# A change to a kernel

A Trainium2 kernel in raw Bass for eight cores. Each change is traced through the code before it is run; then its result is given, and at the end why.

## The inputs

From the reference program:

~~~python
kernel_name = 'mk_seq_preln_d2_jaxref_r8_b1bc8b'
~~~

The reference program's inputs, by name, type and shape, before any split over the cores:

~~~text
L0_attn_x: float32 [8, 256, 128]
L0_attn_Wqkv: float32 [128, 384]
L0_attn_Wproj: float32 [128, 128]
L0_attn_cascade_w: float32 [15]
L0_ffn_w1_w: float32 [512, 128]
L0_ffn_w1_s: float32 [512]
L0_ffn_w2_w: float32 [512, 128]
L0_ffn_w2_s: float32 [512]
L0_ffn_h1_w: float32 [512, 512]
L0_ffn_h1_s: float32 [512]
L0_ffn_h2_w: float32 [512, 512]
L0_ffn_h2_s: float32 [512]
L0_ffn_w3_w: float32 [128, 512]
L0_ffn_w3_s: float32 [128]
L1_attn_W_q: float32 [128, 128]
L1_attn_W_k: float32 [128, 128]
L1_attn_W_v: float32 [128, 128]
L1_attn_W_o: float32 [128, 128]
L1_attn_R: float32 [8, 16]
L1_ffn_gate_w: float32 [128, 8]
L1_ffn_gate_b: float32 [8]
L1_ffn_w1: float32 [8, 128, 512]
L1_ffn_w3: float32 [8, 128, 512]
L1_ffn_w2: float32 [8, 512, 128]
~~~

## The kernel

This version passes the check below. Parts that the changes do not touch are left out, as marked.

~~~python
from contextlib import ExitStack
import numpy as np
import concourse.bass as bass
from concourse import mybir
ALU = mybir.AluOpType
ACT = mybir.ActivationFunctionType
F32 = mybir.dt.float32
BF16 = mybir.dt.bfloat16
I32 = mybir.dt.int32
AX = mybir.AxisListType
P = 128
NCORES, T, D = 8, 256, 128
TB = T // P
BANK = 512
H, HD = 16, 8
HID = 512
HT = HID // P
C, CP = 25, 32
TOP = 32
BITS = 16
ITERS = 10
HG = 4
NG = H // HG
# ... lines 24 to 31 left out
QK_AT = (CP, 2 * CP, 0, 0)
# ... lines 33 to 43 left out
class LayerNorm:
    def __init__(self, nc, r, turn, tp, idle, summed=None):
        self.nc, self.r, self.turn, self.tp, self.idle, self.summed = nc, r, turn, tp, idle, summed
        self.rows = [r.x[:, tb, :] if summed is None else summed[:, tb, 0:D] for tb in range(TB)]
    def vector(self, dve):
        nc, r, turn, sems = self.nc, self.r, self.turn, self.r.norm_sems
        twice, inverse, guess, deviation, root = (r.norm_small[:, i, :] for i in range(5))
        for tb in range(TB):
# ... lines 52 to 56 left out
        for tb in range(TB):
# ... lines 58 to 62 left out
        nc.vector.reciprocal(inverse, twice).then_inc(sems.inverted, 1)
        dve.wait_ge(sems.rooted, turn + 1)
        nc.vector.reciprocal(guess, deviation).then_inc(sems.guessed, 1)
        dve.wait_ge(sems.inverted, turn + 1)
        dve.wait_ge(sems.guessed, turn + 1)
        for tb in range(TB):
            nc.vector.tensor_scalar(root[:, tb:tb + 1], deviation[:, tb:tb + 1], inverse[:, tb:tb + 1], guess[:, tb:tb + 1],
                                    ALU.mult, ALU.add).then_inc(sems.refined, 1)
        for tb in range(TB):
# ... lines 72 to 80 left out
        for tb in range(TB):
            pe.wait_ge(sems.normed, TB * turn + tb + 1)
            nc.tensor.transpose(self.tp[:, tb, 0:P], r.xn[:, tb, :], r.ident[:]).then_inc(sems.turned, 1)
    def scalar(self, act):
# ... lines 85 to 88 left out
        nc.scalar.activation(r.norm_small[:, 3, :], r.norm_moments[:, :, 1], ACT.Sqrt, bias=r.eps[:, 0:1], scale=4.0).then_inc(sems.rooted, 1)
        nc.scalar.activation(r.norm_early[:, 1, :], r.eps[:], (ACT.Exp, ACT.Silu, ACT.Exp, ACT.Silu)[turn])
        if self.summed is not None:
            for tb in range(TB):
                act.wait_ge(sems.normed, TB * turn + tb + 1)
                nc.scalar.activation(r.x[:, tb, :], self.rows[tb], ACT.Copy)
        act.wait_ge(sems.turned, TB * turn + 1)
        nc.scalar.activation(r.xnT[:, 0:P], self.tp[:, 0, 0:P], ACT.Copy)
# ... lines 97 to 126 left out
def project_rotated(nc, r):
    with ExitStack() as ctx:
        def sem(name):
            return ctx.enter_context(nc.semaphore(f"p0_{name}"))
# ... lines 131 to 138 left out
        def _(pe):
# ... lines 140 to 144 left out
            for tb in range(TB):
                last = nc.tensor.matmul(pv[:, tb * D:(tb + 1) * D], r.xnT[:, tb * P:(tb + 1) * P], r.wqkv0[:, 2 * D:3 * D],
# ... lines 147 to 166 left out
        def _(act):
            act.wait_ge(values_ready, 1)
            nc.scalar.activation(r.v0[:].rearrange("p t d -> p (t d)"), pv[:, 0:TB * D], ACT.Copy)
def cascade_attention(nc, r, a):
    with ExitStack() as ctx:
        def sb(name, shape, dt=F32):
            return ctx.enter_context(nc.sbuf_tensor(f"ca_{name}", shape, dt))
        def sem(name):
            return ctx.enter_context(nc.semaphore(f"ca_{name}"))
# ... lines 176 to 187 left out
        attn = sb("attn", [P, TB, D])
        attnT = sb("attnT", [P, TB, P])
        ps = ctx.enter_context(nc.psum_tensor("ca_ps", [P, 2, BANK], F32))
        pb = ctx.enter_context(nc.psum_tensor("ca_pb", [P, BANK], F32))
        pt = ctx.enter_context(nc.psum_tensor("ca_pt", [P, 2, BANK], F32))
        po = ctx.enter_context(nc.psum_tensor("ca_po", [P, TB, H, HD], F32))
        pf = ctx.enter_context(nc.psum_tensor("ca_pf", [P, TB, BANK], F32))
        (scored, scores_copied, bias_ready, maxed, exped, inverted, mixed, turned, probT_copied, weighed,
         all_inverted, normed, attn_turned, attnT_copied) = (sem(n) for n in (
             "scored scores_copied bias_ready maxed exped inverted mixed turned probT_copied weighed "
             "all_inverted normed attn_turned attnT_copied").split())
        block = ctx.enter_context(nc.Block())
        norm = LayerNorm(nc, r, 1, pt, pb[:], pf)
        @block.sync
        def _(sp):
            load_rest(sp, r, a)
        @block.gpsimd
        def _(pool):
            mask_queries(nc, pool, r, EARLY, H)
# ... lines 207 to 213 stand in the diff
            pool.wait_ge(r.stacks_cleared, 3)
            nc.gpsimd.memset(r.v32[:, :, :, HD:HD + 1], 1.0)
            pool.wait_ge(r.ff_w_loaded, 16 * 10)
            nc.gpsimd.tensor_tensor(r.w3T[:], r.w3T[:], r.s3[:].unsqueeze(1).broadcast_to((P, HT, D)), ALU.mult)
        @block.tensor
        def _(pe):
            def score(h):
                pe.wait_ge(r.masked, h + 1)
                if h >= 2:
                    pe.wait_ge(scores_copied, h - 1)
                for tb in range(TB):
                    mine = slice(AT[tb].stop - P, AT[tb].stop)
                    nc.tensor.matmul(ps[:, h % 2, AT[tb]], r.queries[:, h, tb * P:(tb + 1) * P], r.kT[:, 0:KEYS[tb]],
                                     start=True, stop=False, skip_group_check=True)
                    last = nc.tensor.matmul(ps[:, h % 2, mine], r.ident_b[:], r.causal[:], start=False, stop=True,
                                            skip_group_check=True)
                last.then_inc(scored, 1)
            def bias(h):
                for n, tb in enumerate(ORDER):
                    pe.wait_ge(mixed, TB * (h - 1) + n + 1)
                    last = nc.tensor.matmul(pb[:, 0:KEYS[tb]], mix[:, (h - 1) % 2, tb:tb + 1].broadcast_to((P, P)),
                                            prob[:, (h - 1) % 2, AT[tb]], start=(n == 0), stop=(n == TB - 1),
                                            skip_group_check=True)
# ... lines 237 to 244 left out
            def weigh(h):
                pe.wait_ge(probT_copied, h + 1)
                own = slice(h * HD, (h + 1) * HD)
                nc.tensor.matmul(po[:, 0, h, :], probT[:, h % 2, 0:P], r.v0[:, 0, own], start=True, stop=True,
                                 skip_group_check=True)
                nc.tensor.matmul(po[:, 1, h, :], probT[:, h % 2, P:2 * P], r.v0[:, 0, own], start=True, stop=False,
                                 skip_group_check=True)
                nc.tensor.matmul(po[:, 1, h, :], probT[:, h % 2, 2 * P:3 * P], r.v0[:, 1, own], start=False, stop=True,
                                 skip_group_check=True).then_inc(weighed, 1)
# ... lines 254 to 270 left out
            for tb in range(TB):
                nc.tensor.matmul(pf[:, tb, 0:D], r.ident[:], r.x[:, tb, :], start=True, stop=False)
# ... lines 273 to 275 left out
            for tb in range(TB):
                pe.wait_ge(attnT_copied, tb + 1)
                nc.tensor.matmul(pf[:, tb, 0:D], attnT[:, tb, :], r.wo0[:], start=False, stop=True).then_inc(r.x_made, 1)
            norm.tensor(pe)
        @block.scalar
        def _(act):
            def copy_scores(h):
# ... lines 283 to 285 left out
                nc.scalar.activation(scores[:, h % 2, :], ps[:, h % 2, 0:P + T], ACT.Copy, scale=-1.0).then_inc(scores_copied, 1)
            def exps(h):
                for n, tb in enumerate(ORDER):
# ... lines 289 to 291 left out
                    nc.scalar.activation(prob[:, h % 2, AT[tb]], biased[:, h % 2, AT[tb]], ACT.Exp, scale=-1.0,
# ... lines 293 to 299 left out
            nc.scalar.activation(attnT[:, 0, :], pt[:, 0, 0:P], ACT.Copy).then_inc(attnT_copied, 1)
            norm.scalar(act)
        @block.vector
        def _(dve):
            def peak(h):
# ... lines 305 to 307 left out
                for tb in ORDER:
                    if h:
                        nc.vector.tensor_tensor_reduce(biased[:, h % 2, AT[tb]], scores[:, h % 2, AT[tb]], pb[:, 0:KEYS[tb]],
                                                       op0=ALU.add, op1=ALU.min, scale=1.0, scalar=2 * BIG,
# ... lines 312 to 315 left out
            def mixing(h):
                for n, tb in enumerate(ORDER):
                    dve.wait_ge(exped, TB * h + n + 1)
                    nc.vector.reciprocal(rden[:, h % 2, tb:tb + 1], den[:, tb, h:h + 1]).then_inc(inverted, 1)
                    dve.wait_ge(inverted, TB * h + n + 1)
# ... lines 321 to 335 left out
            nc.vector.reciprocal(rall[:], den[:]).then_inc(all_inverted, 1)
# ... lines 337 to 345 left out
def feed_forward(nc, r):
    with ExitStack() as ctx:
        def sb(name, shape, dt=F32):
            return ctx.enter_context(nc.sbuf_tensor(f"ff_{name}", shape, dt))
        def sem(name):
            return ctx.enter_context(nc.semaphore(f"ff_{name}"))
# ... lines 352 to 360 left out
        def _(pe):
            pe.wait_ge(r.ff_w_loaded, 16 * 10)
            for f in range(HT):
                own = slice(f * P, (f + 1) * P)
                nc.tensor.matmul(pu[:, f, 0:T], r.w1T[:, own], r.xnT[:], start=True, stop=True)
                nc.tensor.matmul(pu[:, f, T:2 * T], r.w2T[:, own], r.xnT[:], start=False, stop=True,
                                 skip_group_check=True).then_inc(up, 1)
# ... lines 368 to 381 left out
            for k in range(HT):
                pe.wait_ge(gelued, HT + k + 1)
                for tb in range(TB):
                    last = nc.tensor.matmul(po[:, tb, 0:D], hid[:, 2, k, tb * P:(tb + 1) * P], r.w3T[:, k, :],
# ... lines 386 to 390 left out
        def _(act):
            act.wait_ge(r.ff_w_loaded, 16 * 10)
            for f in range(HT):
# ... lines 394 to 396 left out
                nc.scalar.activation(gate[:, f % 2, :], pu[:, f, 0:T], ACT.Silu, scale=r.s1[:, f:f + 1]).then_inc(gated, 1)
            for layer in range(2):
                for f in range(HT):
                    act.wait_ge(summed, layer * HT + f + 1)
                    nc.scalar.activation(hid[:, layer + 1, f, :], ph[:, f % 2, 0:T], ACT.Gelu,
                                         scale=(r.sh1, r.sh2)[layer][:, f:f + 1]).then_inc(gelued, 1)
            norm.scalar(act)
        @block.vector
        def _(dve):
# ... lines 406 to 410 left out
            for tb in range(TB):
                dve.wait_ge(out_ready, tb + 1)
                nc.vector.tensor_tensor(r.x[:, tb, :], r.x[:, tb, :], po[:, tb, 0:D], ALU.add).then_inc(r.x_made, 1)
            norm.vector(dve)
def project_hashed(nc, r):
    with ExitStack() as ctx:
        def sem(name):
            return ctx.enter_context(nc.semaphore(f"p1_{name}"))
# ... lines 419 to 424 left out
        def _(pe):
            pe.wait_ge(r.attn1_w_loaded, 16 * 4)
            for s in range(2):
                nc.tensor.matmul(pp[:, s, 0:T], r.wqkv1[:, s * D:(s + 1) * D], r.xnT[:], start=True, stop=True).then_inc(projected, 1)
            pe.wait_ge(r.hash_loaded, 16 * H)
            pe.wait_ge(q_ready, 1)
            for tb in range(TB):
                nc.tensor.matmul(ph[:, tb, 0:H * BITS], r.q1T[:, tb * P:(tb + 1) * P], r.hash_rows[:], start=True,
# ... lines 433 to 435 left out
        def _(act):
            act.wait_ge(projected, 1)
            nc.scalar.activation(r.q1T[:], pp[:, 0, 0:T], ACT.Copy).then_inc(q_ready, 1)
        @block.vector
        def _(dve):
            dve.wait_ge(projected, 2)
            nc.vector.tensor_copy(r.k1T[:], pp[:, 1, 0:T])
            for tb in range(TB):
                dve.wait_ge(hashed, tb + 1)
                nc.vector.tensor_scalar(r.bits[:, tb, :, 0, :], ph[:, tb, 0:H * BITS].rearrange("p (h i) -> p h i", i=BITS),
                                        0.0, None, ALU.is_le).then_inc(signed, 1)
            for tb in range(TB):
                dve.wait_ge(signed, tb + 1)
                nc.vector.tensor_scalar(r.bits[:, tb, :, 1, :], r.bits[:, tb, :, 0, :], -1.0, 1.0, ALU.mult, ALU.add)
def clustered_attention(nc, r):
    with ExitStack() as ctx:
        def sb(name, shape, dt=F32):
            return ctx.enter_context(nc.sbuf_tensor(f"cl_{name}", shape, dt))
        def sem(name):
            return ctx.enter_context(nc.semaphore(f"cl_{name}"))
        def per_group(name):
            return [sem(f"{name}{g}") for g in range(NG)]
        rounds = ITERS + 1
        LAG = 2
# ... lines 460 to 466 stand in the diff
        parts = sb("parts", [P, 2, 3, T], BF16)
        W = HG * CP
        ROUNDS = TOP // 8
        GP = HG * TB
        GIVEN = HG * (HD + 1)
        cent_own = sb("cent_own", [P, H * CP])
        cl_size = sb("cl_size", [P, NG])
        cl_rsize = sb("cl_rsize", [P, NG])
        scale = sb("scale", [P, NG])
        top_logit = sb("top_logit", [P, NG, 2])
        total = sb("total", [P, NG, 2])
        ex = sb("ex", [P, NG, T])
        work = sb("work", [P, NG, T])
        best = sb("best", [P, NG, TOP])
        mass = sb("mass", [P, NG])
        base = sb("base", [P, NG, T])
        baseT = sb("baseT", [P, NG, T])
        labelT_f = sb("labelT_f", [P, NG, T])
        given = sb("given", [P, NG, HG, HD + 1])
        peak = sb("peak", [P, NG, GP])
        probT = sb("probT", [P, HG, TB, T])
        outT = sb("outT", [P, 2, T])
        rden = sb("rden", [P, TB, HG])
        factor = sb("factor", [P, TB, HG])
        picked = sb("picked", [P, TB, HG, HD])
        attn = sb("attn", [P, TB, D])
        attnT = sb("attnT", [P, TB, P])
        ps = ctx.enter_context(nc.psum_tensor("cl_ps", [P, 2, BANK], F32))
        pst = ctx.enter_context(nc.psum_tensor("cl_pst", [P, 2, BANK], F32))
        pm = ctx.enter_context(nc.psum_tensor("cl_pm", [P, NG, T], BF16))
        pw = ctx.enter_context(nc.psum_tensor("cl_pw", [P, TB, T], F32))
        po_bank = ctx.enter_context(nc.psum_tensor("cl_po", [P, BANK], F32))
        po = po_bank[:, 0:TB * HG * CP].rearrange("p (t j c) -> p t j c", t=TB, c=CP)
        pbase = ctx.enter_context(nc.psum_tensor("cl_pbase", [P, BANK], F32))
        bits_at = (pm[:, :, 0:P], pw[:].rearrange("p b t -> p (b t)").bitcast(BF16).rearrange("p (g t) -> p g t", g=NG)[:, :, 0:P])
        pn = po_bank[:]
        pl = (ps[:, 1, 0:T], pst[:, 0, 0:T], pst[:, 1, 0:T], pw[:, 1, :])
        pd = (pbase[:, 0:T], pw[:, 0, :])
        tokens_at = slice(3 * P, 3 * P + NG)
# ... lines 506 to 514 stand in the diff
         bars, far_bars, rows_moved) = (sem(n) for n in (
             "tallied summed cl_sized size_inverted scale_ready cent_ready labels_turned labelT_copied logits_ready peaked "
             "logit_maxed softmaxed total_inverted base_ready base_turned base_copied valued masked gave kept own_labels "
             "bars far_bars rows_moved").split())
        (scored, maxed, peak_split, parts_ready, turned, rows_ready, scoredT, exped, weighed, outT_copied, out_turned,
         den_inverted, factored, picked_ready, out_ready, featuresT, features_copied) = (sem(n) for n in (
             "scored maxed peak_split parts_ready turned rows_ready scoredT exped weighed outT_copied out_turned "
             "den_inverted factored picked_ready out_ready featuresT features_copied").split())
        taken, topped, massed, mass_given = (per_group(n) for n in ("taken", "topped", "massed", "mass_given"))
        final = len(steps) - NG
        block = ctx.enter_context(nc.Block())
        norm = LayerNorm(nc, r, 3, ps, po_bank[:], pst)
        @block.tensor
        def _(pe):
            def clear_counts():
                for b in range(2):
                    nc.tensor.matmul(ps[:, b, 0:2 * P], r.warm[:, 0:P], r.warm[:, 0:2 * P], start=True, stop=True)
            def count(n, g):
                if n >= NG:
# ... lines 534 to 540 stand in the diff
                        nc.tensor.matmul(ps[j * CP:(j + 1) * CP, n % 2, at],
# ... lines 542 to 557 stand in the diff
                pe.wait_ge(scaled, n + 1)
                if n >= len(steps) - 2:
                    pe.wait_ge(labelled, n - 1)
                for tb in range(TB):
                    last = nc.tensor.transpose(pst[:, n % 2, tb * P:(tb + 1) * P], far_rows[:, n % 2, tb * P:(tb + 1) * P], r.ident[:])
                last.then_inc(by_token, 1)
            def turn_bits():
                for tb in range(TB):
                    for g in range(NG):
                        last = nc.tensor.transpose(bits_at[tb][:, g, :],
                                                   r.bits[:, tb, g * HG:(g + 1) * HG, :, :].rearrange("p j e i -> p (j e i)"),
                                                   r.ident_b[:])
                    last.then_inc(bits_turned, 1)
            def project_by_tokens(i):
                third = (0, 2)[i]
                if i:
                    pe.wait_ge(q1_ready, 1)
                for tb in range(TB):
                    last = nc.tensor.matmul(po_bank[:, i * TB * D + tb * D:i * TB * D + (tb + 1) * D], r.xnT[:, tb * P:(tb + 1) * P],
                                            r.wqkv1[:, third * D:(third + 1) * D], start=True, stop=True)
                last.then_inc(by_tokens, 1)
            def sum_queries(g):
                for i in range(3):
                    for tb in range(TB):
                        last = nc.tensor.matmul(pn[:, g * W:(g + 1) * W], r.qtok[:, i, tb, :], group_labels(g, tb),
                                                start=(i == tb == 0), stop=(i == 2 and tb == TB - 1))
                last.then_inc(summed, 1)
            def tally(g):
                for tb in range(TB):
                    last = nc.tensor.matmul(ps[:, 0, tokens_at][:, g:g + 1], group_labels(g, tb), r.ones_b[:, 0:1],
                                            start=(tb == 0), stop=(tb == TB - 1), skip_group_check=True)
                last.then_inc(tallied, 1)
            def turn_labels(g):
                for tb in range(TB):
                    last = nc.tensor.transpose(pm[:, g, tb * P:(tb + 1) * P], group_labels(g, tb), r.ident_b[:])
                last.then_inc(labels_turned, 1)
# ... lines 594 to 600 stand in the diff
            def turn_base(g):
                pe.wait_ge(base_ready, g + 1)
                if g:
                    pe.wait_ge(kept, g)
                for t in range(TB):
                    last = nc.tensor.transpose(pbase[:, t * P:(t + 1) * P], base[:, g, t * P:(t + 1) * P], r.ident[:])
                last.then_inc(base_turned, 1)
            def value(g):
                pe.wait_ge(base_copied, g + 1)
                for t in range(TB):
                    last = nc.tensor.matmul(pbase[:, rest_at].rearrange("p (j d) -> p j d", d=HD), baseT[:, g, t * P:(t + 1) * P],
                                            r.v32[:, t, g * HG:(g + 1) * HG, 0:HD], start=(t == 0), stop=(t == TB - 1))
                last.then_inc(valued, 1)
            def give(g):
                pe.wait_ge(masked, g + 1)
# ... lines 616 to 620 left out
            def score(h):
# ... lines 622 to 628 left out
                for tb in range(TB):
                    last = nc.tensor.matmul(ps[:, h % 2, tb * T:(tb + 1) * T], r.qs[:, h, tb * P:(tb + 1) * P], r.ks[:, h, :],
                                            start=True, stop=True)
                last.then_inc(scored, 1)
            def turn_parts(g):
# ... lines 634 to 636 left out
                for tb in range(TB):
                    last = nc.tensor.transpose(pm[:, 0, tb * P:(tb + 1) * P], group_labels(g, tb), r.ident_b[:])
# ... lines 639 to 650 left out
            def weigh(g, heads):
# ... lines 652 to 654 left out
                for kb in range(TB):
                    for j in heads:
                        last = nc.tensor.matmul(pw[j * CP:(j + 1) * CP, 0, :], r.v32[:, kb, g * HG + j, :], probT[:, j, kb, :],
                                                start=(kb == 0), stop=(kb == TB - 1), skip_group_check=True)
                last.then_inc(weighed, len(heads))
            def turn_out(g):
                pe.wait_ge(outT_copied, g + 1)
                if g:
                    pe.wait_ge(picked_ready, g)
                for tb in range(TB):
                    last = nc.tensor.transpose(po[:, tb, :, :].rearrange("p j c -> p (j c)"), outT[:, g % 2, tb * P:(tb + 1) * P],
                                               r.ident[:])
                last.then_inc(out_turned, 1)
            pe.wait_ge(r.masks_loaded, 16 * 4)
            clear_counts()
            for n, g in steps:
# ... lines 671 to 678 stand in the diff
                if n >= 1:
                    distance(*steps[n - 1])
                if n == 3:
                    project_by_tokens(1)
                if n == 8:
                    pe.wait_ge(v_ready, 1)
                if n >= 8:
# ... lines 686 to 692 stand in the diff
            pe.wait_ge(labelled, final + 1)
            sum_queries(0)
            tally(0)
            turn_distance(len(steps) - 2)
            logits(0)
            turn_distance(len(steps) - 1)
            turn_labels(0)
            pe.wait_ge(cl_sized, 1)
            for g in range(1, NG):
                pe.wait_ge(labelled, final + g + 1)
                sum_queries(g)
            for g in range(1, NG):
                tally(g)
            pe.wait_ge(labelT_copied, 1)
            for g in range(1, NG):
# ... lines 708 to 733 left out
            pe.wait_ge(softmaxed, NG)
# ... lines 735 to 771 left out
            value(3)
            weigh(3, (0, 1))
            weigh(3, (2, 3))
            give(3)
            for tb in range(TB):
                nc.tensor.matmul(pst[:, tb, 0:D], r.ident[:], r.x[:, tb, :], start=True, stop=False)
            turn_out(NG - 1)
            keep_warm(nc, r, pw[:].rearrange("p b t -> p (b t)"), 5)
            for tb in range(TB):
                pe.wait_ge(out_ready, NG)
                nc.tensor.transpose(ps[:, tb, 0:P], attn[:, tb, :], r.ident[:]).then_inc(featuresT, 1)
            for tb in range(TB):
                pe.wait_ge(features_copied, TB)
                nc.tensor.matmul(pst[:, tb, 0:D], attnT[:, tb, :], r.wo1[:], start=False, stop=True).then_inc(r.x_made, 1)
            norm.tensor(pe)
        @block.scalar
        def _(act):
            def fill(n):
# ... lines 790 to 798 stand in the diff
                act.wait_ge(logit_maxed, g + 1)
                nc.scalar.activation(ex[:, g, :], pl[g], ACT.Exp, bias=top_logit[:, g, 1:2], scale=scale[:, g:g + 1],
                                     accum_out=total[:, g, 0:1]).then_inc(softmaxed, 1)
            def finish(g):
                act.wait_ge(total_inverted, g + 1)
                act.wait_ge(topped[g], 1)
                nc.scalar.activation(base[:, g, :], work[:, g, :], ACT.Relu, scale=total[:, g, 1:2]).then_inc(base_ready, 1)
            def copy_labels(first, last):
                act.wait_ge(labels_turned, last)
                nc.scalar.activation(labelT_f[:, first:last, :], pm[:, first:last, :], ACT.Copy).then_inc(labelT_copied, 1)
            def copy_base(g):
                act.wait_ge(base_turned, g + 1)
                nc.scalar.activation(baseT[:, g, :], pbase[:, 0:T], ACT.Copy).then_inc(base_copied, 1)
            def keep(g):
                act.wait_ge(gave, g + 1)
                dst = r.base_out[:, :, g * HG:(g + 1) * HG, :].rearrange("p t j d -> p t (j d)")
                nc.scalar.activation(dst, pbase[:, given_at].rearrange("p (t n) -> p t n", t=TB), ACT.Copy).then_inc(kept, 1)
            def copy_rows(h):
                g, j = h // HG, h % HG
                act.wait_ge(turned, g + 1)
                own = slice(j * CP, (j + 1) * CP)
                nc.scalar.activation(r.qs[own, h, :], pm[own, 0, :], ACT.Copy).then_inc(rows_ready, 1)
            def raise_bars(g, heads):
                act.wait_ge(topped[g], 1)
                for j in heads:
                    own = slice(j * CP, j * CP + C)
                    nc.scalar.activation(r.ks[own, g * HG + j, :], work[own, g, :], ACT.Copy, scale=-BIG, bias=-BIG).then_inc(bars, 1)
            def exps(h):
# ... lines 827 to 829 left out
                nc.scalar.activation(probT[:, h % HG, :, :].rearrange("p b t -> p (b t)"), pst[:, h % 2, :], ACT.Exp, scale=SCALE).then_inc(exped, 1)
            def copy_out(g):
# ... lines 832 to 834 left out
                nc.scalar.activation(outT[:, g % 2, :], pw[:, 0, :], ACT.Copy).then_inc(outT_copied, 1)
            for n, g in steps:
                fill(n)
                if n < TB:
                    act.wait_ge(bits_turned, n + 1)
                    nc.scalar.activation(r.bitsT[:, :, n * P:(n + 1) * P], bits_at[n], ACT.Copy, scale=-1.0,
                                         bias=1.0).then_inc(bits_copied, 1)
                if n == LAG:
                    act.wait_ge(by_tokens, 1)
                    nc.scalar.activation(r.q1[:], po_bank[:, 0:TB * D], ACT.Copy).then_inc(q1_ready, 1)
                if n == LAG + 2:
                    act.wait_ge(by_tokens, 2)
                    nc.scalar.activation(r.v32[:, :, :, 0:HD],
                                         po_bank[:, TB * D:2 * TB * D].rearrange("p (t h d) -> p t h d", t=TB, h=H),
                                         ACT.Copy).then_inc(v_ready, 1)
                if n >= 1:
                    scale_distance(n - 1)
            scale_distance(len(steps) - 1)
            softmax(0)
            copy_labels(0, 1)
            copy_labels(1, NG)
# ... lines 856 to 907 left out
            nc.scalar.activation(attnT[:, 0, :], ps[:, 0, 0:P], ACT.Copy).then_inc(features_copied, 1)
            norm.scalar(act)
        @block.gpsimd
        def _(pool):
            def split_part(s, i):
                src = (r.q1T, r.k1T, r.q1)[s][:]
                to = [parts[:, s, m, :] if s < 2 else r.qtok[:, m, :, :].rearrange("p t d -> p (t d)") for m in range(3)]
                if i:
                    pool.wait_ge(split_steps, 4 * s + i)
# ... lines 917 to 923 left out
                op.then_inc(split_steps, 1)
# ... lines 925 to 927 left out
            def place_labels(g):
                pool.wait_ge(labelT_copied, 1 if g == 0 else 2)
                for j in range(HG):
                    own = slice(j * CP, (j + 1) * CP)
# ... lines 932 to 936 left out
            def raise_far_bars(g):
                pool.wait_ge(topped[g], 1)
                pool.wait_ge(own_labels, min(NG, g + 1) * HG)
                for j in (2, 3):
                    own = slice(j * CP, j * CP + C)
# ... lines 942 to 952 left out
        def _(sp):
            for s in range(2):
                sp.wait_ge(split_steps, 4 * (s + 1))
                sp.dma_start(r.parts_dram[s].rearrange("a p t -> p a t"), parts[:, s, :, :]).then_inc(stored, 16)
            sp.wait_ge(stored, 16 * 2)
            sp.wait_ge(r.stacks_cleared, 2)
            for s, (dst, slots) in enumerate(((r.qs, Q_SLOTS), (r.ks, K_SLOTS))):
                for i, part in enumerate(slots):
                    for j in range(HG):
                        at = QK_AT[j] + i * HD
                        sp.dma_start(dst[at:at + HD, j::HG, :], r.parts_dram[s, part].rearrange(
                            "(g j d) t -> j d g t", j=HG, d=HD)[j]).then_inc(r.stacks_loaded, 16)
        @block.vector
        def _(dve):
            def move(n, g):
                dve.wait_ge(filled_ready, n + 1)
                nc.vector.copy_predicated(spread[:, g, :, 0:C],
# ... lines 970 to 977 stand in the diff
                dve.wait_ge(by_token, n + 1)
                nc.vector.tensor_reduce(least[:, g, :].rearrange("p (t j) -> p t j", t=TB), by_cluster(n), AX.X,
                                        ALU.min).then_inc(leasts, 1)
            def label(n, g):
                dve.wait_ge(leasts, n + 1)
                nc.vector.tensor_tensor(r.label[:, :, g * HG:(g + 1) * HG, 0:C], by_cluster(n),
                                        least[:, g, :].rearrange("p (t j) -> p t j", t=TB).unsqueeze(3).broadcast_to((P, TB, HG, C)),
                                        ALU.is_equal).then_inc(labelled, 1)
            def centroids(g):
                dve.wait_ge(summed, 1 if g == 0 else NG)
                own = slice(g * W, (g + 1) * W)
                nc.vector.tensor_tensor(cent_own[:, own], pn[:, own], r.head_mask[:, own], ALU.mult).then_inc(cent_ready, 1)
            def count_tokens(first, last):
                dve.wait_ge(tallied, last)
                nc.vector.tensor_scalar(cl_size[:, first:last], ps[:, 0, tokens_at][:, first:last], 1.0, None,
                                        ALU.max).then_inc(cl_sized, 1)
            def invert_sizes(first, last):
                dve.wait_ge(cl_sized, 1 if first == 0 else 2)
                nc.vector.reciprocal(cl_rsize[:, first:last], cl_size[:, first:last]).then_inc(size_inverted, 1)
            def scales(first, last):
                dve.wait_ge(size_inverted, 1 if first == 0 else 2)
                nc.vector.tensor_scalar(scale[:, first:last], cl_rsize[:, first:last], SCALE, None, ALU.mult).then_inc(scale_ready, 1)
# ... lines 1000 to 1002 left out
            def scale_top(g):
                dve.wait_ge(peaked, g + 1)
                dve.wait_ge(scale_ready, 1 if g == 0 else 2)
                nc.vector.tensor_tensor(top_logit[:, g, 1:2], top_logit[:, g, 0:1], scale[:, g:g + 1],
                                        ALU.mult).then_inc(logit_maxed, 1)
            def invert_total(g):
                dve.wait_ge(softmaxed, g + 1)
                nc.vector.reciprocal(total[:, g, 1:2], total[:, g, 0:1]).then_inc(total_inverted, 1)
# ... lines 1011 to 1025 left out
            def give_mass(g):
                dve.wait_ge(massed[g], 1)
                dve.wait_ge(total_inverted, g + 1)
                nc.vector.tensor_scalar(given[:, g, :, HD], r.pair_mask[:, :, HD], mass[:, g:g + 1], total[:, g, 1:2],
# ... lines 1030 to 1034 left out
            def peaks(h):
                g, j = h // HG, h % HG
                dve.wait_ge(scored, h + 1)
                nc.vector.tensor_reduce(peak[:, g, j * TB:(j + 1) * TB], ps[:, h % 2, :].rearrange("p (b t) -> p b t", b=TB), AX.X, ALU.max,
                                        negate=True).then_inc(maxed, 1)
            def first_part(g):
                dve.wait_ge(maxed, (g + 1) * HG)
                nc.vector.tensor_copy(r.label[:, :, g * HG:(g + 1) * HG, C].rearrange("p t j -> p j t"),
                                      peak[:, g, :].rearrange("p (j t) -> p j t", t=TB)).then_inc(peak_split, 1)
            def second_part(g):
                first, second = (r.label[:, :, g * HG:(g + 1) * HG, C + m].rearrange("p t j -> p j t") for m in range(PARTS))
# ... lines 1046 to 1048 left out
            def move_rows(h):
                g, j = h // HG, h % HG
                dve.wait_ge(turned, g + 1)
                own = slice(j * CP, (j + 1) * CP)
                nc.vector.tensor_copy(r.qs[own, h, :], pm[own, 0, :]).then_inc(rows_moved, 1)
            def invert_den(g):
                dve.wait_ge(out_turned, g + 1)
                nc.vector.reciprocal(rden[:], po[:, :, :, HD]).then_inc(den_inverted, 1)
            def factors(g):
                dve.wait_ge(kept, g + 1)
                dve.wait_ge(den_inverted, g + 1)
                nc.vector.tensor_tensor(factor[:], rden[:], r.base_out[:, :, g * HG:(g + 1) * HG, HD], ALU.mult).then_inc(factored, 1)
            def exact_part(g):
                dve.wait_ge(factored, g + 1)
                nc.vector.tensor_tensor(picked[:], po[:, :, :, 0:HD], factor[:].unsqueeze(3).broadcast_to((P, TB, HG, HD)),
                                        ALU.mult).then_inc(picked_ready, 1)
            def add_rest(g):
                dve.wait_ge(picked_ready, g + 1)
                nc.vector.tensor_tensor(attn[:, :, g * HG * HD:(g + 1) * HG * HD].rearrange("p t (j d) -> p t j d", d=HD),
                                        picked[:], r.base_out[:, :, g * HG:(g + 1) * HG, 0:HD], ALU.add).then_inc(out_ready, 1)
            def combine(g):
                invert_den(g)
                factors(g)
# ... lines 1072 to 1082 stand in the diff
            centroids(0)
            count_tokens(0, 1)
            invert_sizes(0, 1)
            nearest(*before_last)
            scales(0, 1)
            top(0)
            scale_top(0)
            label(*before_last)
            nearest(*last)
            label(*last)
            take(0, 0)
            invert_total(0)
            take(0, 1)
            count_tokens(1, NG)
            take(0, 2)
            centroids(1)
            invert_sizes(1, NG)
            take(0, 3)
            scales(1, NG)
# ... lines 1102 to 1189 left out
            nc.vector.tensor_copy(attnT[:, 1, :], ps[:, 1, 0:P]).then_inc(features_copied, 1)
            norm.vector(dve)
def mixture(nc, r, out_dram):
    with ExitStack() as ctx:
        def sb(name, shape, dt=F32):
            return ctx.enter_context(nc.sbuf_tensor(f"me_{name}", shape, dt))
        def sem(name):
            return ctx.enter_context(nc.semaphore(f"me_{name}"))
# ... lines 1198 to 1217 left out
        top, total, rtotal, pair, rpair = (small[:, i, :] for i in range(5))
        units = [(e, f) for e in range(E) for f in range(HT)]
        @block.tensor
        def _(pe):
            def up_project(u):
# ... lines 1223 to 1226 left out
                nc.tensor.matmul(pu[:, u % DEEP, T:2 * T], r.e_w3[:, e, f * P:(f + 1) * P], r.xnT[:], start=False,
                                 stop=True, skip_group_check=True).then_inc(up, 1)
            def down(u):
# ... lines 1230 to 1233 left out
                for tb in range(TB):
                    last = nc.tensor.matmul(po[:, e % 2, tb * D:(tb + 1) * D], hid[:, u % DEEP, tb * P:(tb + 1) * P],
                                            r.e_w2[:, e * HT + f, :], start=(f == tb == 0), stop=(f == HT - 1),
                                            skip_group_check=True)
# ... lines 1238 to 1260 left out
        def _(dve):
# ... lines 1262 to 1268 left out
            def add_expert(e):
# ... lines 1270 to 1272 left out
                for tb in range(TB):
                    nc.vector.scalar_tensor_tensor(r.x[:, tb, :], po[:, e % 2, tb * D:(tb + 1) * D], comb[:, tb, e:e + 1],
# ... lines 1275 to 1285 left out
            def softmax_logits():
                dve.wait_ge(exped, 1)
                nc.vector.tensor_reduce(total, prob[:, :, 0:E], AX.X, ALU.add).then_inc(step, 1)
                dve.wait_ge(step, 6)
                nc.vector.reciprocal(rtotal, total).then_inc(step, 1)
# ... lines 1291 to 1301 left out
            def weights():
# ... lines 1303 to 1306 left out
                nc.vector.reciprocal(rpair, pair).then_inc(step, 1)
# ... lines 1308 to 1344 left out
def load_rest(sp, r, a):
# ... lines 1346 to 1350 left out
    sp.dma_start(r.s3[:], a["L0_ffn_w3_s"].unsqueeze(0).broadcast_to((P, D))).then_inc(r.ff_w_loaded, 16)
    for i, name in enumerate(("L1_attn_W_q", "L1_attn_W_k", "L1_attn_W_v")):
        sp.dma_start(r.wqkv1[:, i * D:(i + 1) * D], a[name]).then_inc(r.attn1_w_loaded, 16)
    sp.dma_start(r.wo1[:], a["L1_attn_W_o"]).then_inc(r.attn1_w_loaded, 16)
    sp.wait_ge(r.consts_ready, 2)
    for h in range(H):
        sp.dma_start(r.hash_rows[h * HD:(h + 1) * HD, h * BITS:(h + 1) * BITS], a["L1_attn_R"]).then_inc(r.hash_loaded, 16)
    for dst, name in ((r.label, "first_labels"), (r.ties, "tie_rows"),
# ... lines 1359 to 1365 left out
def turn_rotary_weights(nc, pool, r):
    pool.wait_ge(r.wqkv0_loaded, 16)
    for odd in range(2):
        for s in range(2):
            src = r.wqkv0[:, s * D:(s + 1) * D].rearrange("p (h i e) -> p h i e", i=HD // 2, e=2)[:, :, :, odd]
            dst = r.wrot[:, odd, s, :].rearrange("p (h a i) -> p h a i", a=2, i=HD // 2)
            nc.gpsimd.tensor_copy(dst, src.unsqueeze(2).broadcast_to((P, H, 2, HD // 2))).then_inc(r.rotary_weights, 1)
def program(nc, a, out):
    with ExitStack() as ctx:
        def sb(name, shape, dt=F32):
            return ctx.enter_context(nc.sbuf_tensor(name, shape, dt))
        r = Resident()
        r.x, r.xn, r.xnT = sb("x", [P, TB, D]), sb("xn", [P, TB, D]), sb("xnT", [P, T])
# ... lines 1379 to 1381 left out
        r.norm_small, r.norm_early = sb("norm_small", [P, 5, TB]), sb("norm_early", [P, 2, TB])
        r.wqkv0, r.wo0, r.rot = sb("wqkv0", [P, 3 * D]), sb("wo0", [P, D]), sb("rot", [P, 2, 2, T])
        r.wrot, r.cascade = sb("wrot", [P, 2, 2, D]), sb("cascade", [P, H - 1])
        r.cascade_t = sb("cascade_t", [P, H - 1])
        r.head_rows = sb("head_rows", [P, H])
        r.qT, r.kT, r.v0 = sb("qT", [P, T]), sb("kT", [P, T]), sb("v0", [P, TB, D])
        r.queries = sb("queries", [P, H, T])
        r.w1T, r.w2T = sb("w1T", [P, HID]), sb("w2T", [P, HID])
        r.h1T, r.h2T = sb("h1T", [P, HT, HID]), sb("h2T", [P, HT, HID])
        r.w3T, r.s3 = sb("w3T", [P, HT, D]), sb("s3", [P, D])
        r.s1, r.s2, r.sh1, r.sh2 = (sb(n, [P, HT]) for n in ("s1", "s2", "sh1", "sh2"))
        r.wqkv1, r.wo1 = sb("wqkv1", [P, 3 * D]), sb("wo1", [P, D])
        r.q1T, r.k1T, r.q1 = sb("q1T", [P, T]), sb("k1T", [P, T]), sb("q1", [P, TB * D])
        r.qtok = sb("qtok", [P, 3, TB, D], BF16)
        r.v32 = sb("v32", [P, TB, H, CP])
# ... lines 1397 to 1403 stand in the diff
        r.qs, r.ks = sb("qs", [P, H, T], BF16), sb("ks", [P, H, T], BF16)
        r.parts_dram = nc.dram_tensor("qk_parts", [2, 3, P, T], BF16, kind="Internal").ap()
        r.e_w1, r.e_w3 = sb("e_w1", [P, E, HID]), sb("e_w3", [P, E, HID])
        r.e_w2 = sb("e_w2", [P, E * HT, D])
        r.gate_w, r.gate_b = sb("gate_w", [P, E]), sb("gate_b", [P, E])
        def sem(name):
            return ctx.enter_context(nc.semaphore(name))
        r.x_loaded, r.ident_loaded, r.masks_loaded = sem("x_loaded"), sem("ident_loaded"), sem("masks_loaded")
        r.wqkv0_loaded, r.rot_loaded, r.cascade_loaded = sem("wqkv0_loaded"), sem("rot_loaded"), sem("cascade_loaded")
        r.attn_w_loaded, r.ff_w_loaded, r.attn1_w_loaded = sem("attn_w_loaded"), sem("ff_w_loaded"), sem("attn1_w_loaded")
        r.hash_loaded, r.moe_w_loaded = sem("hash_loaded"), sem("moe_w_loaded")
        r.out_stored, r.warm_ready = sem("out_stored"), sem("warm_ready")
        r.x_made, r.norm_sems = sem("x_made"), NormSemaphores()
        (r.norm_sems.stats_ready, r.norm_sems.aggregated, r.norm_sems.var_ready, r.norm_sems.rooted, r.norm_sems.inverted, r.norm_sems.guessed, r.norm_sems.refined,
         r.norm_sems.normed, r.norm_sems.turned) = (
             sem(f"norm_{n}") for n in "stats_ready aggregated var_ready rooted inverted guessed refined normed turned".split())
# ... lines 1420 to 1429 left out
def shape_constants():
# ... lines 1431 to 1446 left out
    init = (np.arange(C) * (T - 1) / (C - 1)).astype(np.int64)
    pick = np.zeros((P, TB, H, CP), bf)
# ... lines 1449 to 1451 left out
    k["tie_rows"] = (np.arange(P) % CP * 2.0 ** -19).astype(f).reshape(P, 1)
    own = np.arange(P)[:, None] // CP == np.arange(HG)[None, :]
    k["head_rows"] = (np.arange(P)[:, None] // HD == np.arange(H)[None, :]).astype(f)
    k["head_mask"] = np.repeat(k["head_rows"], CP, axis=1)
    k["pair_mask"] = own[:, :, None].astype(f) * np.ones((1, 1, HD + 1), f)
    return k
def kernel(**inputs):
# ... lines 1459 to 1471 left out
    out = nc.dram_tensor("out", (T, D), F32, kind="ExternalOutput").ap()
# ... lines 1473 to 1477 left out
~~~

## The check

Each version is built for the chip and then run in the instruction-level simulator with its race detector on. The run must end, and the outputs must be finite and agree with the reference within bounds. A version can fail by a data race, a semaphore race, a deadlock, NaN or inf, wrong values, a read of memory that it has not written, or a refusal by the build. The simulator fills memory that was never written with NaN and refuses most reads of bytes that still belong to an earlier tile.

## Change 1, to the kernel above

~~~diff
--- before.py
+++ after.py
@@ -207,7 +207,6 @@
             nc.gpsimd.memset(r.spread[:, :, :, 0:C], 0.0)
             nc.gpsimd.memset(r.spread[:, :, :, C:CP], 1.0)
             nc.gpsimd.memset(r.ones_b[:], 1.0)
-            nc.gpsimd.memset(r.share_b[:], 1.0 / BITS)
             nc.gpsimd.memset(r.qs[:], 0.0).then_inc(r.stacks_cleared, 1)
             nc.gpsimd.memset(r.ks[:], 1.0).then_inc(r.stacks_cleared, 1)
             nc.gpsimd.memset(r.v32[:], 0.0).then_inc(r.stacks_cleared, 1)
@@ -460,7 +459,7 @@
         steps = [(n, n % NG) for n in range(rounds * NG)]
         spread = r.spread
         filled = sb("filled", [P, 2, C])
-        rsize = sb("rsize", [P, 2])
+        rsize, fresh = sb("rsize", [P, NG]), sb("fresh", [P, 2])
         far_rows = sb("far_rows", [P, 2, T])
         least = sb("least", [P, NG, TB * HG])
         left = sb("left", [P, 3, T])
@@ -506,9 +505,9 @@
         def group_labels(g, tb):
             return r.label[:, tb, g * HG:(g + 1) * HG, :].rearrange("p h c -> p (h c)")
         rest_at, given_at = (slice(T, T + HG * HD), slice(T + HG * HD, T + HG * HD + TB * GIVEN))
-        (labelled, counted, filled_ready, moved, totalled, inverted, far, scaled, by_token, leasts, split_steps, stored, bits_turned,
+        (labelled, counted, filled_ready, moved, inverted, sized, far, scaled, by_token, leasts, split_steps, stored, bits_turned,
          bits_copied, by_tokens, q1_ready, v_ready) = (sem(n) for n in (
-             "labelled counted filled_ready moved totalled inverted far scaled by_token leasts split_steps stored bits_turned "
+             "labelled counted filled_ready moved inverted sized far scaled by_token leasts split_steps stored bits_turned "
              "bits_copied by_tokens q1_ready v_ready").split())
         (tallied, summed, cl_sized, size_inverted, scale_ready, cent_ready, labels_turned, labelT_copied, logits_ready, peaked,
          logit_maxed, softmaxed, total_inverted, base_ready, base_turned, base_copied, valued, masked, gave, kept, own_labels,
@@ -534,7 +533,7 @@
                     pe.wait_ge(labelled, n - NG + 1)
                 elif n >= 2:
                     pe.wait_ge(moved, n - 1)
-                    pe.wait_ge(inverted, n - 1)
+                    pe.wait_ge(sized, n)
                 for tb in range(TB):
                     for j in range(HG):
                         at = slice(j * CP, j * CP + C)
@@ -542,16 +541,14 @@
                                          r.bits[:, tb, g * HG + j, :, :].rearrange("p e i -> p (e i)"), r.label[:, tb, g * HG + j, 0:C],
                                          start=(tb == 0), stop=(tb == TB - 1), skip_group_check=True)
                     for j in range(HG):
-                        last = nc.tensor.matmul(ps[j * CP:(j + 1) * CP, n % 2, P:P + C], r.ones_b[:], r.label[:, tb, g * HG + j, 0:C],
-                                                start=False, stop=(tb == TB - 1), skip_group_check=True)
+                        nc.tensor.matmul(ps[j * CP:(j + 1) * CP, n % 2, P:P + C], r.ones_b[:], r.label[:, tb, g * HG + j, 0:C],
+                                         start=False, stop=(tb == TB - 1), skip_group_check=True)
+                    for j in range(HG):
+                        last = nc.tensor.matmul(ps[j * CP:(j + 1) * CP, n % 2, 2 * P:2 * P + 1], r.label[:, tb, g * HG + j, :],
+                                                r.ones_b[:, 0:1], start=False, stop=(tb == TB - 1), skip_group_check=True)
                 last.then_inc(counted, 1)
-            def total(n, g):
+            def distance(n, g):
                 pe.wait_ge(moved, n + 1)
-                for j in range(HG):
-                    last = nc.tensor.matmul(ps[j * CP:(j + 1) * CP, n % 2, 2 * P:2 * P + 1], spread[:, g, j, :], r.share_b[:],
-                                            start=True, stop=True, skip_group_check=True)
-                last.then_inc(totalled, 1)
-            def distance(n, g):
                 nc.tensor.matmul(pd[n % 2], spread[:, g, :, :].rearrange("p j c -> p (j c)"), r.bitsT[:, g, :],
                                  start=True, stop=True).then_inc(far, 1)
             def turn_distance(n):
@@ -594,7 +591,7 @@
             def logits(g):
                 pe.wait_ge(cent_ready, g + 1)
                 if g == 0:
-                    pe.wait_ge(inverted, len(steps))
+                    pe.wait_ge(sized, len(steps) + 1)
                 if g in (1, 2):
                     pe.wait_ge(labelled, len(steps) - 2 + g)
                 nc.tensor.matmul(pl[g], cent_own[:, g * W:(g + 1) * W], r.k1T[:], start=True, stop=True).then_inc(logits_ready, 1)
@@ -671,8 +668,6 @@
                 count(n, g)
                 if n == 0:
                     turn_bits()
-                if n >= 1:
-                    total(*steps[n - 1])
                 if n == 1:
                     project_by_tokens(0)
                     pe.wait_ge(bits_copied, TB)
@@ -686,7 +681,6 @@
                     nc.tensor.matmul(po_bank[:, 0:T], r.warm[:, 0:P], r.warm[:, 0:T], start=True, stop=True)
                 if n >= 2:
                     turn_distance(n - 2)
-            total(*steps[-1])
             distance(*steps[-1])
             pe.wait_ge(v_ready, 1)
             pe.wait_ge(split_steps, 3 * 4)
@@ -790,9 +784,9 @@
                 act.wait_ge(counted, n + 1)
                 nc.scalar.activation(filled[:, n % 2, :], ps[:, n % 2, P:P + C], ACT.Copy).then_inc(filled_ready, 1)
             def scale_distance(n):
-                act.wait_ge(inverted, n + 1)
+                act.wait_ge(sized, n + 2)
                 act.wait_ge(far, n + 1)
-                nc.scalar.activation(far_rows[:, n % 2, :], pd[n % 2], ACT.Identity, scale=rsize[:, n % 2:n % 2 + 1],
+                nc.scalar.activation(far_rows[:, n % 2, :], pd[n % 2], ACT.Identity, scale=rsize[:, n % NG:n % NG + 1],
                                      bias=r.ties[:, 0:1]).then_inc(scaled, 1)
             def softmax(g):
                 act.wait_ge(scale_ready, 1 if g == 0 else 2)
@@ -970,8 +964,12 @@
                                           filled[:, n % 2, :].bitcast(I32).unsqueeze(1).broadcast_to((P, HG, C)),
                                           ps[:, n % 2, 0:P].rearrange("p (j c) -> p j c", c=CP)[:, :, 0:C]).then_inc(moved, 1)
             def invert(n):
-                dve.wait_ge(totalled, n + 1)
-                nc.vector.reciprocal(rsize[:, n % 2:n % 2 + 1], ps[:, n % 2, 2 * P:2 * P + 1]).then_inc(inverted, 1)
+                dve.wait_ge(counted, n + 1)
+                nc.vector.reciprocal(fresh[:, n % 2:n % 2 + 1], ps[:, n % 2, 2 * P:2 * P + 1]).then_inc(inverted, 1)
+            def keep_size(n, g):
+                dve.wait_ge(inverted, n + 1)
+                nc.vector.copy_predicated(rsize[:, g:g + 1], ps[:, n % 2, 2 * P:2 * P + 1].bitcast(I32),
+                                          fresh[:, n % 2:n % 2 + 1]).then_inc(sized, 1)
             def by_cluster(n):
                 return pst[:, n % 2, 0:T].rearrange("p (t j c) -> p t j c", t=TB, c=CP)[:, :, :, 0:C]
             def nearest(n, g):
@@ -1072,11 +1070,15 @@
                 exact_part(g)
                 add_rest(g)
             dve.wait_ge(r.masks_loaded, 16 * 4)
+            nc.vector.memset(rsize[:], 1.0).then_inc(sized, 1)
+            invert(0)
             for n, g in steps:
                 move(n, g)
                 if n >= LAG:
                     nearest(*steps[n - LAG])
-                invert(n)
+                keep_size(n, g)
+                if n + 1 < len(steps):
+                    invert(n + 1)
                 if n >= LAG:
                     label(*steps[n - LAG])
             before_last, last = steps[-LAG:]
@@ -1397,7 +1399,7 @@
         r.hash_rows = sb("hash_rows", [P, H * BITS])
         r.bits, r.bitsT = sb("bits", [P, TB, H, 2, BITS], BF16), sb("bitsT", [P, NG, T], BF16)
         r.label = sb("label", [P, TB, H, CP], BF16)
-        r.ties, r.ones_b, r.share_b = sb("ties", [P, 1]), sb("ones_b", [P, CP], BF16), sb("share_b", [P, 1], BF16)
+        r.ties, r.ones_b = sb("ties", [P, 1]), sb("ones_b", [P, CP], BF16)
         r.spread = sb("spread", [P, NG, HG, CP], BF16)
         r.head_mask, r.pair_mask = sb("head_mask", [P, H * CP]), sb("pair_mask", [P, HG, HD + 1])
         r.base_out = sb("base_out", [P, TB, H, HD + 1])
~~~

### Trace

1. Hunks in order.
- The `share_b` memset is removed; its tensor goes in the last hunk.
- `rsize` grows to [P, 4] and `fresh` [P, 2] is added, a few bytes each.
- Semaphore `totalled` is replaced by `sized`.
- `count` waits `sized` >= n for n in 2, 3. It adds per-head matmuls into `ps[.., n % 2, 256:257]`, with `label` stationary and `ones_b[:, 0:1]` moving.
- `total` and its calls are removed; `distance` takes over the wait on `moved`.
- `logits(0)` waits `sized` >= 45.
- `scale_distance` waits `sized` >= n + 2 and reads `rsize[:, n % NG]`.
- `invert(n)` waits `counted` and writes `fresh`. `keep_size` is a predicated copy into `rsize[:, g]`.
- The Vector loop gains the `rsize` memset, `invert(0)` and a look-ahead `invert(n + 1)`.

2. Is the new PSUM column accumulated correctly? For tb = 0, each head's first matmul has `start=True` and clears the whole 2 KiB bank on quadrant j. Later writes to column 256 have `start=False`. At tb = 0 the bit is clear, so the write overwrites; at tb = 1 it is set, so the write adds. No later `start=True` hits that quadrant within the count. The result on partition 32j + c is the number of tokens in cluster c of head j. Shapes are lhsT [128, 32], rhs [128, 1], out [32, 1], bf16 into fp32 PSUM. These are legal.

3. Does that equal the old divisor? The old one was the sum of `spread` over 32 bit rows divided by 16, which is the size, held over when a cluster is empty because `move` is predicated. The new one copies 1/size only where the count's bits are non-zero, otherwise keeping the group's last value. With 11 rounds and `g = n % 4`, slot g is reused by steps n, n + 4 and so on. The values agree.

4. What about columns 25..31? `label` is loaded from `first_labels`, built on `np.zeros((P, TB, H, CP))`; the lines that fill it are left out. If the padding is zero, the count on those partitions is 0 and `reciprocal` writes inf into `fresh`. The predicate is 0, so `rsize` stays 1.0 from the memset, and `spread[.., C:CP]` is 1.0, so `far_rows` is finite. Nothing downstream multiplies by the inf. An intermediate infinity does exist in `fresh`, though, which the old padding of ones avoided (128/16 = 8). That leaves a secondary risk.

5. Semaphore values: the memset makes `sized` 1 and `keep_size(k)` makes it k + 2. `count(2)` waits 2, which is `keep_size(0)`. `count(3)` waits 3, which is `keep_size(1)`. `scale_distance(n)` waits n + 2, which is `keep_size(n)`. `logits(0)` waits 45, which is `keep_size(43)`. All are exact, and only Vector increments it.

6. Is bank reuse safe for n >= 4? `count(n)` waits `labelled` >= n - 3, which is `label(n-4)`, issued in Vector iteration n - 2 after `move(n-2)`, `keep_size(n-2)` and `invert(n-1)`. Vector is strict FIFO. For n = 20, `label(16)` is in iteration 18 after `keep_size(18)`, which last reads bank 0. `move(18)` had waited for `fill(18)`. That closes PE against both readers. At the end, `tally(0)` in bank 0 follows `labelled` >= 41, `label(40)`, after `keep_size(42)`, so this closes too.

7. Can the look-ahead deadlock? In iteration m, `invert(m+1)` waits for `count(m+1)`, which needs `label(m-3)`, issued in iteration m - 1. PE reaches it after `distance(m-1)` and `turn_distance(m-2)`. The latter needs `scaled` >= m - 1, hence `sized` >= m, which is `keep_size(m-2)`. All are earlier. At m = 43 no `invert` follows. There is no cycle. `turn_distance(m-1)` overwrites `pst` bank (m-1) % 2 only after `count(m+1)`, which had waited for `label(m-3)`. Closed.

8. Does `rsize[:, g]` race with ScalarE? `keep_size(n)` overwrites what `scale_distance(n-4)` read. `label(n-4)` in iteration n - 2 had waited for `by_token`, which followed `scaled`. Ordered. `fresh` has two slots: `keep_size(n)` waits `inverted` >= n + 1, and `invert(n+1)` writes the other slot.

9. Who else touches the bank that `invert` reads? The old `invert(n)` waited `totalled`; `total` waited `moved` >= n + 1; and `move` waited `filled_ready` >= n + 1. Vector's first access to `ps[:, n % 2]` therefore came after ScalarE's `fill(n)` had completed. The new `invert(n)` has only `dve.wait_ge(counted, n + 1)`. `fill(n)` has `act.wait_ge(counted, n + 1)` and reads `ps[:, n % 2, P:P + C]` on all 128 partitions. `invert(n)` reads `ps[:, n % 2, 2 * P:2 * P + 1]` on all 128 partitions, in the same 2 KiB bank.

10. Does another wait order them? At n = 0, Vector has done `masks_loaded` and the memset, then waits for `counted` 1. ScalarE's first step is `fill(0)`, also waiting for `counted` 1. `filled_ready` is awaited only by `move(0)`, after `invert(0)`. Both reads are released by the same increment. At n = 20, `invert(20)` runs in iteration 19 after `keep_size(19)`, and no `filled_ready` >= 21 precedes it. `fill(20)` waits for nothing from `invert(20)`. The pair is unordered in every step.

11. Is read against read a fault here? The Trainium skill's PSUM page says that two different engines on the same bank and quadrant collide even when both read, at disjoint columns as well, giving an error and wrong data. The columns are 128..152 and 256, at bytes 512..611 and 1024..1027 of one bank, in all four quadrants. It is a bank conflict.

12. Other operands. `copy_predicated` in `keep_size` has one PSUM input (the mask, a 4-byte bitcast), one SBUF input and an SBUF output, so the limit of one PSUM tensor holds. Both SBUF operands start at partition 0. `share_b` has no printed user left. `ones_b` is written in the earlier attention block.

13. Weighing. The arithmetic, the counts on `sized` and PE's reuse of the banks all hold. The removed `total` had also carried the order of `fill(n)` before Vector's first read of the bank. Without it, `invert(0)` and `fill(0)` start on one increment in bank 0, on every schedule. The infinity in `fresh` ranks second. The forecast is a PSUM bank conflict between ScalarE and VectorE, with some doubt over whether two reads are flagged.

Verdict before the run: it fails with a data race (chance of passing: 33 in 100).

### Result

The version failed with a data race.

~~~text
PsumBankConflict: PSUM bank conflict (core 0): Activation READ(cl_ps) and the earlier DVE READ(cl_ps) both use PSUM bank 0, partitions 0-31, and nothing orders them: the earlier instruction is DVE instruction #198 and engine Activation is only synchronized with DVE instructions through #196.
Prior Instruction I-3510 : DVE Reciprocal wait:S[cl_counted]>=1 out=[dt.float32@cl_fresh_set:[[2, 128], [1, 1]]] in=[dt.float32@cl_ps_set+256:[[1024, 128], [1, 1]]]  update:S[cl_inverted]++1
Current Instruction I-2989 : ACT Activation wait:S[cl_counted]>=1 out=[dt.float32@cl_filled_set:[[50, 128], [1, 25]]] in=[dt.float32@cl_ps_set+128:[[1024, 128], [1, 25]], 0, 1, 0] func=ActivationFunctionType.Copy  update:S[cl_filled_ready]++1
~~~

## Why change 1 failed

Another version passed the same check. Against the failing version (the hunks that bear on the fault; 2 others are left out):

~~~diff
--- before.py
+++ after.py
@@ -207,6 +207,8 @@
             nc.gpsimd.memset(r.spread[:, :, :, 0:C], 0.0)
             nc.gpsimd.memset(r.spread[:, :, :, C:CP], 1.0)
             nc.gpsimd.memset(r.ones_b[:], 1.0)
+            nc.gpsimd.memset(r.floor_b[:, 0:1], 0.0)
+            nc.gpsimd.memset(r.floor_b[:, 1:2], 2.0 ** -47)
             nc.gpsimd.memset(r.qs[:], 0.0).then_inc(r.stacks_cleared, 1)
             nc.gpsimd.memset(r.ks[:], 1.0).then_inc(r.stacks_cleared, 1)
             nc.gpsimd.memset(r.v32[:], 0.0).then_inc(r.stacks_cleared, 1)
@@ -497,7 +499,8 @@
         po_bank = ctx.enter_context(nc.psum_tensor("cl_po", [P, BANK], F32))
         po = po_bank[:, 0:TB * HG * CP].rearrange("p (t j c) -> p t j c", t=TB, c=CP)
         pbase = ctx.enter_context(nc.psum_tensor("cl_pbase", [P, BANK], F32))
-        bits_at = (pm[:, :, 0:P], pw[:].rearrange("p b t -> p (b t)").bitcast(BF16).rearrange("p (g t) -> p g t", g=NG)[:, :, 0:P])
+        filled_at = pm[:].rearrange("p g t -> p (g t)").bitcast(F32)[:, 0:C]
+        bits_at = (po_bank[:, TB * D:2 * TB * D].bitcast(BF16).rearrange("p (g t) -> p g t", g=NG), pw[:].rearrange("p b t -> p (b t)").bitcast(BF16).rearrange("p (g t) -> p g t", g=NG)[:, :, 0:P])
         pn = po_bank[:]
         pl = (ps[:, 1, 0:T], pst[:, 0, 0:T], pst[:, 1, 0:T], pw[:, 1, :])
         pd = (pbase[:, 0:T], pw[:, 0, :])
@@ -534,6 +537,8 @@
                 elif n >= 2:
                     pe.wait_ge(moved, n - 1)
                     pe.wait_ge(sized, n)
+                if n >= 1:
+                    pe.wait_ge(filled_ready, n)
                 for tb in range(TB):
                     for j in range(HG):
                         at = slice(j * CP, j * CP + C)
@@ -541,11 +546,14 @@
                                          r.bits[:, tb, g * HG + j, :, :].rearrange("p e i -> p (e i)"), r.label[:, tb, g * HG + j, 0:C],
                                          start=(tb == 0), stop=(tb == TB - 1), skip_group_check=True)
                     for j in range(HG):
-                        nc.tensor.matmul(ps[j * CP:(j + 1) * CP, n % 2, P:P + C], r.ones_b[:], r.label[:, tb, g * HG + j, 0:C],
-                                         start=False, stop=(tb == TB - 1), skip_group_check=True)
+                        nc.tensor.matmul(filled_at[j * CP:(j + 1) * CP, :], r.ones_b[:], r.label[:, tb, g * HG + j, 0:C],
+                                         start=(tb == 0), stop=(tb == TB - 1), skip_group_check=True)
                     for j in range(HG):
-                        last = nc.tensor.matmul(ps[j * CP:(j + 1) * CP, n % 2, 2 * P:2 * P + 1], r.label[:, tb, g * HG + j, :],
-                                                r.ones_b[:, 0:1], start=False, stop=(tb == TB - 1), skip_group_check=True)
+                        nc.tensor.matmul(ps[j * CP:(j + 1) * CP, n % 2, 2 * P:2 * P + 2], r.label[:, tb, g * HG + j, :],
+                                         r.ones_b[:, 0:2], start=False, stop=False, skip_group_check=True)
+                for j in range(HG):
+                    last = nc.tensor.matmul(ps[j * CP:(j + 1) * CP, n % 2, 2 * P:2 * P + 2], r.ones_b[:], r.floor_b[:],
+                                            start=False, stop=True, skip_group_check=True)
                 last.then_inc(counted, 1)
             def distance(n, g):
                 pe.wait_ge(moved, n + 1)
@@ -782,7 +790,7 @@
         def _(act):
             def fill(n):
                 act.wait_ge(counted, n + 1)
-                nc.scalar.activation(filled[:, n % 2, :], ps[:, n % 2, P:P + C], ACT.Copy).then_inc(filled_ready, 1)
+                nc.scalar.activation(filled[:, n % 2, :], filled_at, ACT.Copy).then_inc(filled_ready, 1)
             def scale_distance(n):
                 act.wait_ge(sized, n + 2)
                 act.wait_ge(far, n + 1)
@@ -965,7 +973,7 @@
                                           ps[:, n % 2, 0:P].rearrange("p (j c) -> p j c", c=CP)[:, :, 0:C]).then_inc(moved, 1)
             def invert(n):
                 dve.wait_ge(counted, n + 1)
-                nc.vector.reciprocal(fresh[:, n % 2:n % 2 + 1], ps[:, n % 2, 2 * P:2 * P + 1]).then_inc(inverted, 1)
+                nc.vector.reciprocal(fresh[:, n % 2:n % 2 + 1], ps[:, n % 2, 2 * P + 1:2 * P + 2]).then_inc(inverted, 1)
             def keep_size(n, g):
                 dve.wait_ge(inverted, n + 1)
                 nc.vector.copy_predicated(rsize[:, g:g + 1], ps[:, n % 2, 2 * P:2 * P + 1].bitcast(I32),
~~~

The message's pair is `invert(0)` and `fill(0)`. Change 1 replaced the wait on `totalled` by `dve.wait_ge(counted, n + 1)`, the same increment that releases `fill(n)`, and moved `invert(n)` ahead of `move(n)` in the Vector engine's order. The Reciprocal reads column 256 of `ps` bank 0 while the Activation reads columns 128 to 152 of it. `filled_ready` is awaited only in `move(0)`, issued after `invert(0)`, so nothing orders the two reads.

In the kernel before change 1, `invert(n)` followed `move(n)` on the Vector engine, and `move(n)` waited `filled_ready` >= n + 1, so `fill(n)` had finished before `invert(n)` began. The path through `total`, which waited `moved` >= n + 1, gave the same order a second time.

The rule comes from the message and the Trainium skill's PSUM page: two engines may not use one bank and quadrant together, even for two reads of disjoint columns. The page measured an error status and wrong data on trn2, so a chip would be harmed too when the reads overlap.

The repair is a cure. It moves the filler sums to `filled_at` in the bank of `pm`, and `fill` reads there, so ScalarE leaves the bank of `ps` that `invert` reads. The added `pe.wait_ge(filled_ready, n)` keeps the Tensor engine from rewriting that single area before ScalarE has read it.

The trace in hindsight. Steps 9 and 10 decided it: they found both reads released by `counted` >= 1, with `filled_ready` awaited only after `invert(0)`. Step 11 applied the bank rule to two reads.

Step 13 is false where it says that the removed `total` had carried the order of `fill(n)` before Vector's first read of the bank. That first read was `move(n)`, which waits `filled_ready` itself and still does. The order was lost because `invert(n)` now stands ahead of `move(n)`; left behind it, `invert(n)` would have been ordered after `fill(n)` without `total`.

Step 13's doubt, whether two reads are flagged, is settled: they are. Step 4's infinity rests on left-out label lines, and its first read, in `keep_size(0)`, was not reached by this run. The passing version does not have it: `invert` reads column `2 * P + 1`, where the matmul with `floor_b` adds 2^-47 from each of 128 rows, 2^-40 in all, while the predicate column gets 0.0. With zero padding the reciprocal is 2^40, which is finite. Whether the infinity alone would have failed the check is not run.

To carry over. When a change removes an instruction that stood between two engines' accesses to one PSUM bank, or moves an access ahead of another instruction of its engine, list the order that the waits passed before it carried, and check every remaining pair on that bank, reads against reads included.
